# A change to a kernel

A Trainium2 kernel in raw Bass. Each change is traced through the code before it is run; then its result is given, and at the end why.

## The inputs

From the reference program:

~~~python
kernel_name = 'mk_macaron_d1_jaxref_r4_1d248c'
_drawn_inputs = setup_inputs
def setup_inputs(seed: int=0):
    np.random.seed(seed)
    _w = jnp.asarray
    def _L0_attn_setup():
        import jax, jax.numpy as jnp
        import numpy as np
        import math
        B, S, D = (4, 512, 256)
        H = 16
        HD = D // H
        DL = 64
        LAMBDA_DECAY = 0.01
        key = jax.random.key(seed)
        ks = jax.random.split(key, 8)
        sc = lambda fan_in: 1.0 / math.sqrt(fan_in)
        return {'x': jax.random.normal(ks[0], (B, S, D), dtype=jnp.float32), 'W_q': jax.random.normal(ks[1], (D, D), dtype=jnp.float32) * sc(D), 'W_k': jax.random.normal(ks[2], (D, D), dtype=jnp.float32) * sc(D), 'W_v': jax.random.normal(ks[3], (D, D), dtype=jnp.float32) * sc(D), 'W_o': jax.random.normal(ks[4], (D, D), dtype=jnp.float32) * sc(D), 'W_down_kv': jax.random.normal(ks[5], (D, DL), dtype=jnp.float32) * sc(D), 'W_up_k': jax.random.normal(ks[6], (DL, D), dtype=jnp.float32) * sc(DL), 'W_up_v': jax.random.normal(ks[7], (DL, D), dtype=jnp.float32) * sc(DL)}
    _L0_attn_in = _L0_attn_setup()
    def _L0_ffn_setup():
        import jax, jax.numpy as jnp
        import numpy as np
        EMBED = 256
        NUM_EXPERTS = 8
        TOP_K = 2
        key = jax.random.key(seed)
        ks = jax.random.split(key, 6)
        scale = EMBED ** (-0.5)
        return {'x': jax.random.normal(ks[0], (4, 1024, EMBED), jnp.float32), 'router_w': jax.random.normal(ks[1], (EMBED, NUM_EXPERTS), jnp.float32) * scale, 'router_b': jnp.zeros((NUM_EXPERTS,), jnp.float32), 'we_gate': jax.random.normal(ks[2], (NUM_EXPERTS, EMBED, EMBED), jnp.float32) * scale, 'we_up': jax.random.normal(ks[3], (NUM_EXPERTS, EMBED, EMBED), jnp.float32) * scale, 'we_down': jax.random.normal(ks[4], (NUM_EXPERTS, EMBED, EMBED), jnp.float32) * scale}
    _L0_ffn_in = _L0_ffn_setup()
    _d = {'L0_attn_x': _L0_attn_in['x'], 'L0_attn_W_q': _L0_attn_in['W_q'], 'L0_attn_W_k': _L0_attn_in['W_k'], 'L0_attn_W_v': _L0_attn_in['W_v'], 'L0_attn_W_o': _L0_attn_in['W_o'], 'L0_attn_W_down_kv': _L0_attn_in['W_down_kv'], 'L0_attn_W_up_k': _L0_attn_in['W_up_k'], 'L0_attn_W_up_v': _L0_attn_in['W_up_v'], 'L0_ffn_router_w': _L0_ffn_in['router_w'], 'L0_ffn_router_b': _L0_ffn_in['router_b'], 'L0_ffn_we_gate': _L0_ffn_in['we_gate'], 'L0_ffn_we_up': _L0_ffn_in['we_up'], 'L0_ffn_we_down': _L0_ffn_in['we_down']}
    _x0 = _d['L0_attn_x']
    _d['L0_attn_x'] = jax.random.normal(jax.random.fold_in(jax.random.key(seed), 1), (16, 1024, 256), dtype=_x0.dtype)
    del _x0
    return _d
def setup_inputs(seed=0):
    import zlib
    import numpy as np
    out = dict(_drawn_inputs(seed))
    spreads = {'L0_ffn_router_b': (0.0, 0.1)}
    factors = {}
    for name, (base, spread) in spreads.items():
        noise = np.random.default_rng([zlib.crc32(name.encode()), seed]).standard_normal(out[name].shape)
        drawn = base * np.exp(spread * noise) if base else spread * noise
        out[name] = jnp.asarray(drawn.astype(out[name].dtype))
    for name, factor in factors.items():
        out[name] = (out[name] * factor).astype(out[name].dtype)
    return out
~~~

## The kernel

This version passes the check below. Parts that the changes do not touch are left out, as marked.

~~~python
import concourse.bass as bass
from concourse import mybir
from contextlib import ExitStack
import numpy as np
F32 = mybir.dt.float32
BF16 = mybir.dt.bfloat16
I32 = mybir.dt.int32
U32 = mybir.dt.uint32
ACT = mybir.ActivationFunctionType
ALU = mybir.AluOpType
AX = mybir.AxisListType
D = 256
S = 1024
H = 16
HD = 16
DL = 64
# ... lines 17 to 23 stand in the diff
        self.sem, self.n, self.items, self.seen, self.hold = sem, 0, [], {}, []
    def do(self, f, *after, mark=True):
        waits = []
        after, self.hold = [*self.hold, *after], []
        for tok in after:
            if tok is None:
                continue
            s, v, key = tok
            if self.seen.get(key, 0) < v:
                self.seen[key] = v
                waits.append((s, v))
        tok = None
        if mark:
            self.n += 1
            tok = (self.sem, self.n, id(self.sem))
        self.items.append((waits, f, (self.sem, 1) if mark else None))
        return tok
    def dma(self, stream, out, in_, *after):
        self.do(lambda e: e.dma_start(out, in_), *after, mark=False)
        waits, f, _ = self.items[-1]
        self.items[-1] = (waits, f, (stream.sem, 16))
        return stream.count()
    def last(self):
        return (self.sem, self.n, id(self.sem)) if self.n else None
# ... lines 48 to 54 left out
class Stream:
    def __init__(self, sem):
        self.sem, self.n = sem, 0
    def count(self):
        self.n += 16
        return self.last()
    def last(self):
        return (self.sem, self.n, id(self.sem)) if self.n else None
class Core:
    def __init__(self, nc, ctx):
        self.nc, self.ctx, self.streams = nc, ctx, []
        self.pe, self.dve, self.act, self.pool, self.sp = (
            Queue(self.sem(n)) for n in ("s_pe", "s_dve", "s_act", "s_pool", "s_sp"))
        ps = ctx.enter_context(nc.psum_tensor("psum", [128, 4096], F32))
        self.bank = [ps[:, 512 * i:512 * i + 512] for i in range(8)]
        self.A = self.bank[0:2]
        self.T = [ps[:, 1024:2048], ps[:, 2048:3072]]
        self.V = ps[:, 3072:4096]
# ... lines 73 to 76 left out
    def stream(self, name):
        self.streams.append(Stream(self.sem(name)))
        return self.streams[-1]
    def unit(self, fill, use):
        i = self.a_n % 2
        self.a_n += 1
        tok = fill(self.A[i], self.a_free[i])
        self.a_free[i] = use(self.A[i], tok)
    def meet(self):
        at = [q.last() for q in (self.pe, self.dve, self.act, self.pool, self.sp)]
        at += [s.last() for s in self.streams]
        for q in (self.pe, self.dve, self.act, self.pool, self.sp):
            q.hold = at
    def mm(self, out, lhsT, rhs, *after, start=True, stop=True, mark=True):
        return self.pe.do(lambda e: e.matmul(out, lhsT, rhs, start=start, stop=stop), *after, mark=mark)
    def tr(self, out, in_, ident, *after, mark=True):
        return self.pe.do(lambda e: e.transpose(out, in_, ident), *after, mark=mark)
# ... lines 94 to 98 left out
        self.banks, self.n, self.free = banks, 0, [None] * len(banks)
# ... lines 100 to 103 left out
def moe(c, NT, xin, out, xs, ys, cst, w, begin, tag):
    nc, pe, dve, act, pool, sp = c.nc, c.pe, c.dve, c.act, c.pool, c.sp
    ctx = ExitStack()
    def sb(name, shape, dt=F32):
        return ctx.enter_context(nc.sbuf_tensor(tag + name, shape, dt))
# ... lines 109 to 112 left out
    ident = sb("ident", [128, 128])
# ... lines 114 to 120 left out
    P = sb("P", [128, NT, 2])
    EX = sb("EX", [128, NT, 2])
    M = sb("M", [128, NT, 2])
    XB = 5
    X = sb("X", [128, XB, 4, D])
# ... lines 126 to 136 left out
    base = sb("base", [128, 2, E])
# ... lines 138 to 140 left out
    s_w, s_wb, s_pad = (c.stream(tag + n) for n in ("w", "wb", "pad"))
# ... lines 142 to 157 left out
    NG = NT // 4
# ... lines 159 to 167 left out
    for g in range(NG):
# ... lines 169 to 172 left out
        for t in range(4):
            a2 = dv(lambda e, t=t, z=z: e.bn_aggr(mv[:, z, t, :], st[:, z, t, :]), a)
# ... lines 175 to 191 left out
        i, bank, free = ring.take()
# ... lines 193 to 210 left out
        i, bank, free = ring.take()
# ... lines 212 to 227 left out
        for t in range(4):
            for k in range(2):
# ... lines 230 to 232 left out
                wts, f, _ = pool.items[-1]
# ... lines 234 to 265 left out
    for x in range(E):
        pool.do(lambda e, x=x: e.indirect_dma_start(
            xs, bass.IndirectOffsetOnAxis(ap=padi[:, x:x + 1], axis=0), zero[:], None), padr, mark=False)
        wts, f, _ = pool.items[-1]
# ... lines 270 to 325 left out
    def xload(j):
        def f(e):
            r = e.value_load(tabR[0:1, j:j + 1], min_val=0, max_val=8 * CB - 1)
            return e.dma_start(xg[:, j % NX], xs[bass.ds(r * 128, 128), :])
        sp.do(f, tabs, *quiet, n_tr.get(j - NX), mark=False)
        wts, f, _ = sp.items[-1]
        sp.items[-1] = (wts, f, (s_xg[j % NX].sem, 16))
        xl[j] = s_xg[j % NX].count()
    def trx(j):
        i, bank, free = tx.take()
# ... lines 336 to 338 left out
        tx.free[i] = xtd[j] = act.do(lambda e: e.activation(xgT[:, j % 2], bank[:, 0:256], ACT.Copy), tok, gud.get(j - 2))
    def gate_up(j):
        def f(e):
            r = e.value_load(tabE[0:1, j:j + 1], min_val=0, max_val=E - 1)
            rE[j] = r
            return None
        pe.do(f, tabs, mark=False)
        i, bank, free = gu.take()
# ... lines 347 to 351 left out
        a = act.do(lambda e: e.activation(sg[:, j % 2], bank[:, 0:256], ACT.Silu), tok, hd.get(j - 2), quiet[2])
        hd[j] = gu.free[i] = dv(lambda e: e.tensor_tensor(hb[:, j % 2], sg[:, j % 2], bank[:, 256:512], ALU.mult), a,
                                trh.get(j - 2))
    def trh_(j):
        i, bank, free = th.take()
        for k in range(2):
            tok = c.tr(bank[:, 128 * k:128 * k + 128], hb[:, j % 2, 128 * k:128 * k + 128], ident[:], hd[j], free)
        trh[j] = tok
        th.free[i] = htd[j] = dv(lambda e: e.tensor_copy(hT[:, j % 2], bank[:, 0:256]), tok, dwn.get(j - 2))
    def down(j):
        i, bank, free = yk.take()
        for k in range(2):
            tok = pe.do(lambda e, k=k, bank=bank: e.matmul(
                bank[:, 0:D], hT[:, j % 2, 128 * k:128 * k + 128], wdn[:, k, bass.ds(rE[j] * D, D)],
# ... lines 366 to 368 left out
        cp = (lambda e: e.activation(yb[:, j % NYB], bank[:, 0:D], ACT.Copy)) if j % 2 else (
            lambda e: e.tensor_copy(yb[:, j % NYB], bank[:, 0:D]))
        a = yk.free[i] = eng.do(cp, tok, s_yo[j % NYB].last())
        ydone[j] = sp.dma(s_yo[j % NYB], ys[128 * j:128 * j + 128, :], yb[:, j % NYB], a)
# ... lines 373 to 387 left out
    yall = [s.last() for s in s_yo]
    quiet = [dve.last(), act.last(), pe.last()]
    CBF = 3
    Xc = X[:, 0:CBF]
    Yg = sb("Yg", [128, CBF, 4, 2, D]) if False else None
    Y = sb("Y", [128, CBF, 8, D])
    s_cl = [c.stream(f"{tag}cl{i}") for i in range(CBF)]
    s_cg = [c.stream(f"{tag}cg{i}") for i in range(CBF)]
    s_co = [c.stream(f"{tag}co{i}") for i in range(CBF)]
    last = {}
    for g in range(NG):
        z = g % CBF
        ld = sp.dma(s_cl[z], Xc[:, z], xv[g], *quiet, *yall, s_co[z].last())
        for t in range(4):
            for k in range(2):
                pool.do(lambda e, t=t, k=k, g=g, z=z: e.indirect_dma_start(
                    Y[:, z, 2 * t + k, :], None, ys[0:128 * NB, :],
                    bass.IndirectOffsetOnAxis(ap=yi[:, 4 * g + t, k:k + 1], axis=0)), *yall, rows, last.get(g - CBF), mark=False)
                wts, f, _ = pool.items[-1]
                pool.items[-1] = (wts, f, (s_cg[z].sem, 16))
                got = s_cg[z].count()
        for t in range(4):
            a = dv(lambda e, t=t, z=z, g=g: e.scalar_tensor_tensor(
                Xc[:, z, t], Y[:, z, 2 * t], G[:, 4 * g + t, 0:1], Xc[:, z, t], ALU.mult, ALU.add), ld, got, gates)
        for t in range(4):
            a2 = dv(lambda e, t=t, z=z, g=g: e.scalar_tensor_tensor(
                Xc[:, z, t], Y[:, z, 2 * t + 1], G[:, 4 * g + t, 1:2], Xc[:, z, t], ALU.mult, ALU.add), a)
        last[g] = a2
        sp.dma(s_co[z], ov[g], Xc[:, z], a2)
    ctx.close()
    return [s.last() for s in s_co]
def attention(c, B, x1, x2, parts, mdram, cst, w):
    nc, pe, dve, act, pool, sp = c.nc, c.pe, c.dve, c.act, c.pool, c.sp
    ctx = ExitStack()
    def sb(name, shape, dt=F32):
        return ctx.enter_context(nc.sbuf_tensor("at_" + name, shape, dt))
    qst = sb("qst", [99, NS, 2, S], BF16)
    kst = sb("kst", [99, NS, 2, S], BF16)
    P = sb("P", [128, NP, S])
    NSD = 40
    Sd = sb("Sd", [128, NSD, 128])
    V = sb("V", [128, 2, 8, H, 17])
    XR = sb("XR", [128, 8, D])
# ... lines 431 to 445 stand in the diff
    wo = sb("wo", [128, 2, D])
    wd = sb("wd", [128, 2, DL])
    wuk = sb("wuk", [DL, D])
    wuv = sb("wuv", [DL, D])
    wkT = Ou[:, 0:512].rearrange("p (k d) -> p k d", k=2)
    wkv = sb("wkv", [128, 2, DL])
    st = sb("st", [128, 6])
    mv = sb("mv", [128, 8, 2])
# ... lines 454 to 466 stand in the diff
    s_res = [c.stream(f"at_res{i}") for i in range(2)]
    s_yr = [c.stream(f"at_yr{i}") for i in range(2)]
    def fold(a):
        return a.rearrange("(k p) n -> p k n", p=128)
    for dst, src in ((ident[:], cst["ident"]), (decn[:], cst["decn"]), (decp[:], cst["decp"]),
                     (Dm[:], cst["dm"]), (wq[:], fold(w["q"])), (wk[:], fold(w["k"])),
                     (wkT, fold(w["v"])), (wd[:], fold(w["down"])), (wuk[:], w["upk"]),
                     (wuv[:], w["upv"]), (wo[:], fold(w["o"]))):
        loaded = sp.dma(s_w, dst, src)
    ones_k = dve.do(lambda e: e.memset(kst[96:99, :, :, :], 1.0))
    ones_v = dve.do(lambda e: e.memset(V[:, :, :, :, 16:17], 1.0))
    v0 = dve.do(lambda e: e.memset(c.V, 0.0))
    wsum = dve.do(lambda e: e.tensor_tensor(wk[:], wk[:], wkT, ALU.add), loaded)
    wqs = dve.do(lambda e: e.tensor_scalar_mul(wq[:], wq[:], 1.0 / 16.0), loaded)
    fT = {}
    for i in range(2):
        def fill(bank, free, i=i):
            for j in range(2):
                t = c.tr(bank[:, 128 * j:128 * j + 128], wk[:, i, 128 * j:128 * j + 128], ident[:],
                         wsum, loaded, free)
            return t
        def use(bank, tok, i=i):
            fT[i] = dve.do(lambda e: e.tensor_copy(
                Ou[:, 0:512].rearrange("p (j i q) -> p j i q", j=2, i=2)[:, :, i, :],
                bank[:, 0:256].rearrange("p (j q) -> p j q", j=2)), tok, wsum)
            return fT[i]
        c.unit(fill, use)
    def fill_wkv(bank, free):
        for i in range(2):
            for j in range(2):
                t = c.mm(bank[:, i * DL:(i + 1) * DL], Ou[:, 256 * j + 128 * i:256 * j + 128 * i + 128],
# ... lines 498 to 501 left out
    c.unit(fill_wkv, use_wkv)
    setup = dve.last()
    xdone = {}
    vdone = {}
    pdone = {}
    vread = {}
    def prep(b):
        ld = sp.dma(s_x, XR[:], x1[b].rearrange("(t p) d -> p t d", p=128), pe.last() if b else None)
        for t in range(8):
            s1 = dve.do(lambda e, t=t: e.bn_stats(st[:], XR[:, t, :]), ld, dve.last())
            ag = dve.do(lambda e, t=t: e.bn_aggr(mv[:, t, :], st[:]), s1)
            if t % 3 == 2:
                yield
        a = dve.do(lambda e: e.tensor_scalar_add(ve[:], mv[:, :, 1], EPS), ag)
        a2 = act.do(lambda e: e.activation(sq[:], ve[:], ACT.Sqrt), a)
        a3 = dve.do(lambda e: e.reciprocal(rs[:], sq[:]), a2)
        n1 = dve.do(lambda e: e.tensor_tensor(sq[:], rs[:], rs[:], ALU.mult), a3)
        n2 = dve.do(lambda e: e.tensor_tensor(sq[:], sq[:], ve[:], ALU.mult), n1)
        n3 = dve.do(lambda e: e.tensor_scalar(sq[:], sq[:], -0.5, 1.5, ALU.mult, ALU.add), n2)
        n4 = dve.do(lambda e: e.tensor_tensor(rs[:], rs[:], sq[:], ALU.mult), n3)
        for t in range(8):
            xn = dve.do(lambda e, t=t: e.tensor_scalar(XR[:, t, :], XR[:, t, :], mv[:, t, 0:1], rs[:, t:t + 1],
                                                       ALU.subtract, ALU.mult), n4, ag)
            if t % 4 == 3:
                yield
        xTd = {}
        for ch in range(2):
            for k in range(2):
                def fill(bank, free, ch=ch, k=k):
                    for t in range(4):
                        tok = c.tr(bank[:, 128 * t:128 * t + 128], XR[:, 4 * ch + t, 128 * k:128 * k + 128],
                                   ident[:], xn, free)
                    return tok
                def use(bank, tok, ch=ch, k=k):
                    xTd[ch] = act.do(lambda e: e.activation(xT[:, k, 512 * ch:512 * ch + 512], bank[:], ACT.Copy),
                                     tok, prepd.get(b - 1))
                    return xTd[ch]
                c.unit(fill, use)
                yield
        latd = {}
        for ch in range(2):
            def fill(bank, free, ch=ch):
                for k in range(2):
                    tok = c.mm(bank[0:DL, :], wkv[:, k, :], xT[:, k, 512 * ch:512 * ch + 512], xTd[ch], setup, free,
                               start=(k == 0), stop=(k == 1))
                return tok
            def use(bank, tok, ch=ch):
                latd[ch] = act.do(lambda e: e.activation(lat[:, 512 * ch:512 * ch + 512], bank[0:DL, :], ACT.Copy), tok)
                return latd[ch]
            c.unit(fill, use)
            yield
        for kind in range(2):
            for hf in range(2):
                for ch in range(2):
                    def fill(bank, free):
                        sl = slice(512 * ch, 512 * ch + 512)
                        if kind == 0:
                            for k in range(2):
                                tok = c.mm(bank[:], wq[:, k, 128 * hf:128 * hf + 128], xT[:, k, sl], xTd[ch], wqs, free,
                                           start=(k == 0), stop=(k == 1))
                        else:
                            tok = c.mm(bank[:], wuk[:, 128 * hf:128 * hf + 128], lat[:, sl], latd[ch], free)
# ... lines 564 to 571 stand in the diff
                        dec = (decn, decp)[v]
# ... lines 573 to 594 stand in the diff
                for j in range(2):
                    t = 2 * t2 + j
                    tok = c.mm(bank[:, 256 * j:256 * j + 256], lat[:, 128 * t:128 * t + 128], wuv[:], latd[t // 4], free)
                return tok
            def use(bank, tok):
                vdone[b] = act.do(lambda e, t2=t2, b=b: e.activation(
                    V[:, b % 2, 2 * t2:2 * t2 + 2, :, 0:16],
                    bank[:].rearrange("p (t h d) -> p t h d", t=2, h=H), ACT.Copy), tok, vread.get(b - 2))
                return vdone[b]
            c.unit(fill, use)
            yield
        prepd[b] = pe.last()
    prepd = {}
    st_pool = {}
    stfree = {}
    filled = {}
    qpat = ((0, 48), (48, 80), (80, 96))
    NH = B * H
    def fill_stack(n):
        b, h = divmod(n, H)
        s = n % NS
        free = tdone.get((n - NS) // 4) if n >= NS else None
        more = [*pdone[b], free]
        src = parts[b % 2]
        qd = qst[:, s, :, :]
        kd = kst[:, s, :, :]
        for p, (r0, r1) in enumerate(((0, 3), (3, 5), (5, 6))):
            for r in range(r0, r1):
                sp.dma(s_st[s], qd[16 * r:16 * r + 16], src[0, h, p], *more)
        sp.dma(s_st[s], kd[0:48], src[1, h].rearrange("p d v t -> (p d) v t"), *more)
        sp.dma(s_st[s], kd[48:80], src[1, h, 0:2].rearrange("p d v t -> (p d) v t"), *more)
        filled[n] = sp.dma(s_st[s], kd[80:96], src[1, h, 0], *more)
        if h == H - 1:
            stfree[b] = filled[n]
    tdone = {}
    sdfree = [None] * NSD
    sdlist = list(range(NSD))
    sdslot = {}
    sdtok = {}
    mrow = {}
    mdone = {}
    def pieces(t, c0, c1, diag_last):
        out = []
        if diag_last:
            left = [(0, 0, 128 * t, 0), (128 * t, 128 * t + 128, 896 - 128 * t, 1), (896, 128 * t, 128, 0)]
        else:
            left = [(0, 0, 128 * t, 0), (128 * t + 128, 128 * t + 128, 896 - 128 * t, 1)]
        for col, key, n, side in left:
            a, z = max(col, c0), min(col + n, c1)
# ... lines 644 to 654 stand in the diff
                for u in range(2):
                    def fill(bank, free):
                        for col, key, ln, side in pieces(t, 512 * u, 512 * u + 512, True):
                            tok = c.mm(bank[:, col - 512 * u:col - 512 * u + ln],
# ... lines 659 to 755 stand in the diff
                    tok = c.tr(bank[:, 128 * t:128 * t + 128], Ou[:, 512 * ch + 128 * t:512 * ch + 128 * t + 128],
                               ident[:], ev, free)
                wfold["o"] = tok
# ... lines 759 to 851 stand in the diff
    return {
        "tri": (i[:, None] < i[None, :]).astype(np.float32),
# ... lines 854 to 861 stand in the diff
        'L0_attn_W_up_v', 'L0_ffn_router_w', 'L0_ffn_router_b', 'L0_ffn_we_gate', 'L0_ffn_we_up', 'L0_ffn_we_down']
_ROUTE = ("ident", "tri", "misc", "jf")
def program(nc, a, cst, out):
    B = 16
    x, wq, wk, wv, wo, wdn, wuk, wuv, rw, rb, eg, eu, ed = a
    with ExitStack() as ctx:
        c = Core(nc, ctx)
        x1 = nc.dram_tensor("x1", [B, S, D], F32).ap()
        x2 = nc.dram_tensor("x2", [B, S, D], F32).ap()
# ... lines 871 to 877 stand in the diff
            return t.rearrange("b s d -> (b s) d")
        moe(c, B * S // 128, flat(x), flat(x1), xs, ys, cst, we, [], "m1")
        c.meet()
        attention(c, B, x1, x2, parts, mdram, cst, wa)
        c.meet()
        moe(c, B * S // 128, flat(x2), flat(out), xs, ys, cst, we, [], "m2")
        ends = [s.last() for s in c.streams if s.n]
        block = ctx.enter_context(nc.Block())
        @block.sync
        def _(e):
            c.sp.run(e)
            for sem, n, _k in ends:
                e.wait_ge(sem, n)
        @block.scalar
        def _(e):
            c.act.run(e)
        @block.vector
        def _(e):
            c.dve.run(e)
        @block.tensor
        def _(e):
            c.pe.run(e)
        @block.gpsimd
        def _(e):
            c.pool.run(e)
def kernel(**inputs):
# ... lines 904 to 907 left out
    for name in _INS:
        v = np.ascontiguousarray(inputs[name])
        arrays[f"in_{name}"] = v
        args.append(nc.dram_tensor(f"in_{name}", v.shape, mybir.dt.from_np(v.dtype), kind="ExternalInput").ap())
    cst = {}
    for name, v in consts().items():
        arrays[f"const_{name}"] = v
        cst[name] = nc.dram_tensor(f"const_{name}", v.shape, F32, kind="ExternalInput").ap()
    out = nc.dram_tensor("out", (16, S, D), F32, kind="ExternalOutput").ap()
# ... lines 917 to 919 left out
~~~

## The check

Each version is built for the chip and then run in the instruction-level simulator with its race detector on. The run must end, and the outputs must be finite and agree with the reference within bounds. A version can fail by a data race, a semaphore race, a deadlock, NaN or inf, wrong values, a read of memory that it has not written, or a refusal by the build. The simulator fills memory that was never written with NaN and refuses most reads of bytes that still belong to an earlier tile.

## Change 1, to the kernel above

~~~diff
--- before.py
+++ after.py
@@ -17,7 +17,8 @@
 E = 8
 LAM = 0.01
 EPS = 1e-5
-NS = 9
+NS = 10
+FAR = (float(np.exp(LAM * S / 4)), float(np.exp(-LAM * S / 4)))
 NP = 6
 class Queue:
     def __init__(self, sem):
@@ -431,15 +432,14 @@
     xT = sb("xT", [128, 2, S])
     lat = sb("lat", [DL, S])
     pt = sb("pt", [128, 2, 3, 512], BF16)
-    qf = sb("qf", [128, 512])
-    qv = sb("qv", [128, 2, 512])
+    qf = sb("qf", [128, 2, 512])
     OT = sb("OT", [128, 8, D])
     OF = sb("OF", [128, 2, 512])
     Ou = sb("Ou", [128, S])
     res = sb("res", [128, 2, D])
     ident = sb("ident", [128, 128])
-    decn = sb("decn", [128, S])
-    decp = sb("decp", [128, S])
+    decn = sb("decn", [128, 512])
+    decp = sb("decp", [128, 512])
     Dm = sb("Dm", [128, 128])
     wq = sb("wq", [128, 2, D])
     wk = sb("wk", [128, 2, D])
@@ -454,13 +454,14 @@
     ve = sb("ve", [128, 8])
     sq = sb("sq", [128, 8])
     rs = sb("rs", [128, 8])
-    mx = sb("mx", [128, 2, 4, 8, 3])
-    m = sb("m", [128, 2, 32])
-    mT = sb("mT", [32, 128])
-    mTr = sb("mTr", [32, 128])
-    mp = sb("mp", [32, 3, 128], BF16)
+    mx = sb("mx", [128, 4, 8, 3])
+    m = sb("m", [128, 4, 8])
+    mT = sb("mT", [8, 2, 128])
+    mTr = sb("mTr", [8, 2, 128])
+    mp = sb("mp", [8, 2, 3, 128], BF16)
     rc = sb("rc", [128, 4, 4])
-    s_w, s_x, s_m, s_y = (c.stream("at_" + n) for n in ("w", "x", "m", "y"))
+    s_w, s_x = (c.stream("at_" + n) for n in ("w", "x"))
+    s_m = [c.stream(f"at_m{i}") for i in range(2)]
     s_pt = [c.stream(f"at_pt{i}") for i in range(2)]
     s_st = [c.stream(f"at_st{i}") for i in range(NS)]
     s_mr = [c.stream(f"at_mr{i}") for i in range(NS)]
@@ -564,8 +565,11 @@
                         return tok
                     def use(bank, tok):
                         prev = st_pool.get("q")
-                        st_pool["f"] = act.do(lambda e: e.activation(qf[:], bank[:], ACT.Copy), tok, prev)
+                        for v in range(2):
+                            st_pool["f"] = act.do(lambda e, v=v, far=far: e.activation(
+                                qf[:, v], bank[:], ACT.Copy, scale=far[v]), tok, prev)
                         return st_pool["f"]
+                    far = (FAR[ch], FAR[1 - ch])
                     c.unit(fill, use)
                     yield
                     for v in range(2):
@@ -573,22 +577,20 @@
                         z = v
                         dd = st_pool.get(("d", z))
                         a = pool.do(lambda e, v=v, dec=dec, ch=ch: e.tensor_tensor(
-                            qv[:, v, :], qf[:], dec[:, 512 * ch:512 * ch + 512], ALU.mult), st_pool["f"], dve.last(), loaded,
-                            st_pool.get(("c", z)))
-                        a1 = dve.do(lambda e, v=v, z=z: e.tensor_copy(pt[:, z, 0, :], qv[:, v, :]), a, dd)
+                            qf[:, v], qf[:, v], dec[:], ALU.mult), st_pool["f"], loaded, st_pool.get(("c", z)))
                         yield
-                        a2 = pool.do(lambda e, v=v, z=z: e.tensor_tensor(qv[:, v, :], qv[:, v, :], pt[:, z, 0, :], ALU.subtract),
+                        a1 = dve.do(lambda e, v=v, z=z: e.tensor_copy(pt[:, z, 0, :], qf[:, v, :]), a, dd)
+                        a2 = pool.do(lambda e, v=v, z=z: e.tensor_tensor(qf[:, v, :], qf[:, v, :], pt[:, z, 0, :], ALU.subtract),
                                      a1)
-                        a3 = dve.do(lambda e, v=v, z=z: e.tensor_copy(pt[:, z, 1, :], qv[:, v, :]), a2)
                         yield
-                        a4 = pool.do(lambda e, v=v, z=z: e.tensor_tensor(pt[:, z, 2, :], qv[:, v, :], pt[:, z, 1, :],
+                        a3 = dve.do(lambda e, v=v, z=z: e.tensor_copy(pt[:, z, 1, :], qf[:, v, :]), a2)
+                        a4 = pool.do(lambda e, v=v, z=z: e.tensor_tensor(pt[:, z, 2, :], qf[:, v, :], pt[:, z, 1, :],
                                                                        ALU.subtract), a3)
                         st_pool[("c", z)] = a4
                         st_pool["q"] = a4
                         for p in range(3):
                             dst = parts[b % 2, kind, 8 * hf:8 * hf + 8, p, :, v, 512 * ch:512 * ch + 512]
                             st_pool[("d", z)] = sp.dma(s_pt[z], dst, pt[:, z, p, :], a4, stfree.get(b - 2))
-                        yield
         pdone[b] = [s_pt[0].last(), s_pt[1].last()]
         for t2 in range(4):
             def fill(bank, free):
@@ -644,11 +646,11 @@
             if z > a:
                 out.append((a, key + a - col, z - a, side))
         return out
-    def s_pass(g):
-        z = g % 2
-        for hh in range(4):
-            n = 4 * g + hh
-            s = n % NS
+    def s_stream():
+        late = []
+        for n in range(NH):
+            s, z = n % NS, n % 4
+            assert n in filled
             for t in range(8):
                 slot = sdlist.pop(0)
                 sdslot[(n, t)] = slot
@@ -659,97 +661,118 @@
                                        qst[0:96, s, side, 128 * t:128 * t + 128],
                                        kst[0:96, s, 1 - side, key:key + ln], filled[n], free)
                         return tok
-                    def use(bank, tok):
+                    def use(bank, tok, s=s, z=z, t=t, slot=slot):
                         if u == 0:
-                            return dve.do(lambda e, hh=hh, t=t: e.tensor_reduce(
-                                mx[:, z, hh, t, 0:1], bank[:, 0:512], op=ALU.max, axis=AX.X), tok, mdone.get(g - 2))
-                        dve.do(lambda e, hh=hh, t=t: e.tensor_reduce(
-                            mx[:, z, hh, t, 1:2], bank[:, 0:384], op=ALU.max, axis=AX.X), tok, mdone.get(g - 2))
-                        sdtok[(n, t)] = dve.do(lambda e, hh=hh, t=t, slot=slot: e.tensor_tensor_reduce(
+                            return dve.do(lambda e: e.tensor_reduce(
+                                mx[:, z, t, 0:1], bank[:, 0:512], op=ALU.max, axis=AX.X), tok, mdone.get(n - 4))
+                        dve.do(lambda e: e.tensor_reduce(
+                            mx[:, z, t, 1:2], bank[:, 0:384], op=ALU.max, axis=AX.X), tok)
+                        sdtok[(n, t)] = dve.do(lambda e: e.tensor_tensor_reduce(
                             out=Sd[:, slot, :], in0=bank[:, 384:512], in1=Dm[:], scale=1.0, scalar=-3.0e38,
-                            op0=ALU.mult, op1=ALU.max, accum_out=mx[:, z, hh, t, 2:3]), tok, sdfree[slot], loaded)
+                            op0=ALU.mult, op1=ALU.max, accum_out=mx[:, z, t, 2:3]), tok, sdfree[slot], loaded)
                         return sdtok[(n, t)]
                     c.unit(fill, use)
+                    sdone[0] += 1
                     yield
-        mdone[g] = dve.do(lambda e: e.tensor_reduce(m[:, z, :], mx[:, z].rearrange("p h t k -> p (h t) k"),
-                                                   op=ALU.max, axis=AX.X), dve.last(), sdtok.get(("mfree", g - 2)))
-        for hh in range(4):
-            for t in range(8):
-                n = 4 * g + hh
-                slot = sdslot[(n, t)]
-                i = 8 * hh + t
-                sdtok[(n, t)] = pool.do(lambda e, slot=slot, i=i: e.tensor_tensor(
-                    Sd[:, slot, :], Sd[:, slot, :], m[:, z, i:i + 1].to_broadcast([128, 128]), ALU.subtract), mdone[g])
-        sdtok[("mfree", g)] = sdtok[(n, 7)]
-        def fill(bank, free):
-            return c.tr(bank[0:32, 0:128], m[:, z, :], ident[:], mdone[g], free)
-        def use(bank, tok):
-            return dve.do(lambda e: e.tensor_scalar_mul(mT[:], bank[0:32, 0:128], -1.0), tok, pool.last())
-        mtr = {}
-        def fill2(bank, free):
-            mtr[0] = fill(bank, free)
-            return mtr[0]
-        c.unit(fill2, use)
-        yield
-        t0 = dve.last()
-        t1 = dve.do(lambda e: e.tensor_copy(mp[:, 0, :], mT[:]), t0, s_m.last())
-        t2 = dve.do(lambda e: e.tensor_tensor(mTr[:], mT[:], mp[:, 0, :], ALU.subtract), t1)
-        t3 = dve.do(lambda e: e.tensor_copy(mp[:, 1, :], mTr[:]), t2)
-        t4 = dve.do(lambda e: e.tensor_tensor(mp[:, 2, :], mTr[:], mp[:, 1, :], ALU.subtract), t3)
-        sdtok[("mfree", g)] = sdtok[("mfree", g)]
-        wr = sp.dma(s_m, mdram[z].rearrange("c h t -> h c t").rearrange("h c (t q) -> (h t) c q", q=128)
-                    if False else mdram[z], mp[:], t4, mrow.get(("r", g - 2)))
-        for hh in range(4):
-            n = 4 * g + hh
-            s = n % NS
+                if late and t in (0, 1, 2):
+                    late.pop(0)()
+            late = maxima(n)
+        for f in late:
+            f()
+    def maxima(n):
+        s, z = n % NS, n % 4
+        mdone[n] = dve.do(lambda e: e.tensor_reduce(m[:, z, :], mx[:, z], op=ALU.max, axis=AX.X),
+                          sdtok[(n, 7)], mread.get(n - 4))
+        for t in range(8):
+            slot = sdslot[(n, t)]
+            sdtok[(n, t)] = pool.do(lambda e, slot=slot, t=t: e.tensor_tensor(
+                Sd[:, slot, :], Sd[:, slot, :], m[:, z, t:t + 1].to_broadcast([128, 128]), ALU.subtract), mdone[n])
+        mread[n] = sdtok[(n, 7)]
+        y = n % 2
+        t0 = {}
+        def turn():
+            def fill(bank, free):
+                mt = c.tr(bank[0:8, 0:128], m[:, z, :], ident[:], mdone[n], free)
+                mreadpe[n] = mt
+                return mt
+            def use(bank, tok):
+                t0[0] = dve.do(lambda e: e.tensor_scalar_mul(mT[:, y], bank[0:8, 0:128], -1.0), tok)
+                return t0[0]
+            c.unit(fill, use)
+        def split():
+            t1 = dve.do(lambda e: e.tensor_copy(mp[:, y, 0, :], mT[:, y]), t0[0], wrote.get(n - 2))
+            t2 = dve.do(lambda e: e.tensor_tensor(mTr[:, y], mT[:, y], mp[:, y, 0, :], ALU.subtract), t1)
+            t3 = dve.do(lambda e: e.tensor_copy(mp[:, y, 1, :], mTr[:, y]), t2)
+            t0[1] = dve.do(lambda e: e.tensor_tensor(mp[:, y, 2, :], mTr[:, y], mp[:, y, 1, :], ALU.subtract), t3)
+        def send():
+            wrote[n] = sp.dma(s_m[y], mdram[z], mp[:, y], t0[1], mrow.get(n - 4))
             for v in range(2):
                 mrow[n] = sp.dma(s_mr[s], qst[96:99, s, v, :].rearrange("c (t q) -> c t q", q=128),
-                                 mdram[z, 8 * hh:8 * hh + 8].rearrange("t c q -> c t q"), wr,
-                                 tdone.get((n - NS) // 4) if n >= NS else None)
-                for_r = mrow[n]
-            mrow[("r", g)] = for_r
-        mrow[("all", g)] = [mrow[4 * g + hh] for hh in range(4)]
+                                 mdram[z].rearrange("t c q -> c t q"), wrote[n], free_of(n))
+        return [turn, split, send]
+    def free_of(n):
+        return tdone[(n - NS) // 4] if n >= NS else None
+    mread, mreadpe, wrote = {}, {}, {}
+    sdone = [0]
     pfree = [None] * NP
-    pn = [0]
     tfree = [None, None]
-    tn = [0]
     pvfree = [v0]
-    def t_pass(g):
+    late_work = []
+    def t_stream():
+        pn = tn = 0
+        ready, bufs = [], []
+        for g in range(NH // 4):
+            for kb in range(8):
+                for hh in range(4):
+                    n = 4 * g + hh
+                    s = n % NS
+                    i = tn % 2
+                    tn += 1
+                    bank = c.T[i]
+                    for u in range(2):
+                        for col, q0, ln, side in pieces(kb, 512 * u, 512 * u + 512, False):
+                            c.mm(bank[:, col:col + ln], kst[0:99, s, side, 128 * kb:128 * kb + 128],
+                                 qst[0:99, s, 1 - side, q0:q0 + ln], filled[n], mrow[n], ones_k, tfree[i], mark=False)
+                    slot = sdslot[(n, kb)]
+                    tok = c.tr(bank[:, 128 * kb:128 * kb + 128], Sd[:, slot, :], ident[:], sdtok[(n, kb)], tfree[i])
+                    sdfree[slot] = tok
+                    sdlist.append(slot)
+                    pi = pn % NP
+                    pn += 1
+                    ex = act.do(lambda e, pi=pi, bank=bank: e.activation(P[:, pi, :], bank, ACT.Exp), tok, pfree[pi])
+                    tfree[i] = ex
+                    bufs.append((pi, ex))
+                    if kb == 7 and hh == 3:
+                        tdone[g] = tok
+                    yield g
+                    if ready and hh == 0:
+                        pv_half(*ready, 0)
+                    if ready and hh == 1:
+                        pv_half(*ready, 1)
+                        if ready[1] == 7:
+                            finish(ready[0])
+                        ready = []
+                ready, bufs = [g, kb, bufs], []
+        pv_half(*ready, 0)
+        pv_half(*ready, 1)
+        finish(ready[0])
+    def pv_half(g, kb, pv, ch):
         b = g // 4
-        pv = []
-        for kb in range(8):
-            bufs = []
-            for hh in range(4):
-                n = 4 * g + hh
-                s = n % NS
-                i = tn[0] % 2
-                tn[0] += 1
-                bank = c.T[i]
-                for u in range(2):
-                    for col, q0, ln, side in pieces(kb, 512 * u, 512 * u + 512, False):
-                        c.mm(bank[:, col:col + ln], kst[0:99, s, side, 128 * kb:128 * kb + 128],
-                             qst[0:99, s, 1 - side, q0:q0 + ln], filled[n], mrow[n], ones_k, tfree[i])
-                slot = sdslot[(n, kb)]
-                tok = c.tr(bank[:, 128 * kb:128 * kb + 128], Sd[:, slot, :], ident[:], sdtok[(n, kb)], tfree[i])
-                sdfree[slot] = tok
-                sdlist.append(slot)
-                pi = pn[0] % NP
-                pn[0] += 1
-                ex = act.do(lambda e, pi=pi, bank=bank: e.activation(P[:, pi, :], bank, ACT.Exp), tok, pfree[pi])
-                tfree[i] = ex
-                bufs.append((pi, ex))
-                yield
-                if len(pv) == 4 and hh == 1:
-                    emit_pv(g, b, kb - 1, pv)
-                    pv = []
-            pv = bufs
-        tdone[g] = pe.last()
-        emit_pv(g, b, 7, pv)
-        pd = pe.last()
-        vread[b] = pd
-        ev = act.do(lambda e: e.activation(Ou[:], c.V, ACT.Copy), pd, wfold["o"])
+        for hh in range(4):
+            pi, ex = pv[hh]
+            h = (4 * g + hh) % H
+            tok = c.mm(c.V[32 * hh:32 * hh + 17, 512 * ch:512 * ch + 512], V[:, b % 2, kb, h, :],
+                       P[:, pi, 512 * ch:512 * ch + 512], ex, vdone[b], ones_v, pvfree[0],
+                       start=(kb == 0), stop=(kb == 7))
+            if ch == 1:
+                pfree[pi] = tok
+    def finish(g):
+        vread[g // 4] = pe.last()
+        ev = act.do(lambda e: e.activation(Ou[:], c.V, ACT.Copy), pe.last(), wfold["o"])
         pvfree[0] = ev
-        yield
+        late_work.append(normed(g, ev))
+    def normed(g, ev):
+        b = g // 4
         for ch in range(2):
             def fill(bank, free):
                 for t in range(4):
@@ -759,93 +782,88 @@
                 return tok
             def use(bank, tok):
                 v4 = bank[:].rearrange("p (t h x) -> p t h x", t=4, h=4)
-                r1 = dve.do(lambda e, v4=v4: e.reciprocal(rc[:], v4[:, :, :, 16]), tok, dve.last())
+                r1 = dve.do(lambda e, v4=v4: e.reciprocal(rc[:], v4[:, :, :, 16]), tok, wfold.get("rc"))
                 g4 = 64 * (g % 4)
-                return dve.do(lambda e, v4=v4, ch=ch, g4=g4: e.tensor_tensor(
+                wfold["rc"] = dve.do(lambda e, v4=v4, ch=ch, g4=g4: e.tensor_tensor(
                     OT[:, 4 * ch:4 * ch + 4, g4:g4 + 64].rearrange("p t (h x) -> p t h x", h=4),
                     v4[:, :, :, 0:16], rc[:].rearrange("p t (h o) -> p t h o", o=1).to_broadcast([128, 4, 4, 16]),
                     ALU.mult), r1, wfold.get("otr"))
+                return wfold["rc"]
             c.unit(fill, use)
             yield
-        if g % 4 == 3:
-            otd = dve.last()
-            for ch in range(2):
-                ofd = None
-                for k in range(2):
-                    def fill(bank, free):
-                        for t in range(4):
-                            tok = c.tr(bank[:, 128 * t:128 * t + 128], OT[:, 4 * ch + t, 128 * k:128 * k + 128],
-                                       ident[:], otd, free)
-                        wfold["otr"] = tok
-                        return tok
-                    def use(bank, tok):
-                        wfold["of"] = act.do(lambda e, k=k: e.activation(OF[:, k, :], bank[:], ACT.Copy), tok, wfold.get("pj"))
-                        return wfold["of"]
-                    c.unit(fill, use)
-                    yield
-                for t in range(4):
-                    tt = 4 * ch + t
-                    r = tt % 2
-                    ld = sp.dma(s_res[r], res[:, r, :], x1[b, 128 * tt:128 * tt + 128, :], s_yr[r].last())
-                    def fill(bank, free):
-                        for k in range(2):
-                            tok = c.mm(bank[:, 0:D], OF[:, k, 128 * t:128 * t + 128], wo[:, k, :], wfold["of"], free,
-                                       start=(k == 0), stop=(k == 1))
-                        wfold["pj"] = tok
-                        return tok
-                    def use(bank, tok):
-                        rr = dve.do(lambda e, r=r: e.tensor_tensor(res[:, r, :], bank[:, 0:D], res[:, r, :], ALU.add), tok, ld)
-                        sp.dma(s_yr[r], x2[b, 128 * tt:128 * tt + 128, :], res[:, r, :], rr)
-                        return rr
-                    c.unit(fill, use)
-                    yield
+        if g % 4 < 3:
+            return
+        otd = wfold["rc"]
+        for ch in range(2):
+            for k in range(2):
+                def fill(bank, free):
+                    for t in range(4):
+                        tok = c.tr(bank[:, 128 * t:128 * t + 128], OT[:, 4 * ch + t, 128 * k:128 * k + 128],
+                                   ident[:], otd, free)
+                    wfold["otr"] = tok
+                    return tok
+                def use(bank, tok):
+                    wfold["of"] = act.do(lambda e, k=k: e.activation(OF[:, k, :], bank[:], ACT.Copy), tok, wfold.get("pj"))
+                    return wfold["of"]
+                c.unit(fill, use)
+                yield
+            for t in range(4):
+                tt = 4 * ch + t
+                r = tt % 2
+                ld = sp.dma(s_res[r], res[:, r, :], x1[b, 128 * tt:128 * tt + 128, :], s_yr[r].last())
+                def fill(bank, free):
+                    for k in range(2):
+                        tok = c.mm(bank[:, 0:D], OF[:, k, 128 * t:128 * t + 128], wo[:, k, :], wfold["of"], free,
+                                   start=(k == 0), stop=(k == 1))
+                    wfold["pj"] = tok
+                    return tok
+                def use(bank, tok):
+                    rr = dve.do(lambda e, r=r: e.tensor_tensor(res[:, r, :], bank[:, 0:D], res[:, r, :], ALU.add), tok, ld)
+                    sp.dma(s_yr[r], x2[b, 128 * tt:128 * tt + 128, :], res[:, r, :], rr)
+                    return rr
+                yield
+                c.unit(fill, use)
+                yield
     wfold = {"o": setup}
-    def emit_pv(g, b, kb, pv):
-        for ch in range(2):
-            for hh in range(4):
-                pi, ex = pv[hh]
-                h = (4 * g + hh) % H
-                tok = c.mm(c.V[32 * hh:32 * hh + 17, 512 * ch:512 * ch + 512], V[:, b % 2, kb, h, :],
-                           P[:, pi, 512 * ch:512 * ch + 512], ex, vdone[b], ones_v, pvfree[0],
-                           start=(kb == 0), stop=(kb == 7))
-                if ch == 1:
-                    pfree[pi] = tok
     for _ in prep(0):
         pass
-    for n in range(min(NS, 8)):
-        fill_stack(n)
-    nfill = min(NS, 8)
-    for _ in s_pass(0):
+    nf = 0
+    while nf < min(NS, NH):
+        if nf // H not in pdone:
+            break
+        fill_stack(nf)
+        nf += 1
+    ss = s_stream()
+    LEAD = 8
+    while sdone[0] < min(2 * (32 + LEAD), 16 * NH):
+        next(ss)
+    gp, gb = None, 1
+    step = 0
+    for g in t_stream():
+        if step % 32 == 0:
+            while nf < min(NH, 4 * g + NS):
+                while nf // H not in pdone:
+                    next(gp)
+                fill_stack(nf)
+                nf += 1
+        if gp is None and gb < B and g >= 4 * gb - 5 and step % 32 >= 8:
+            gp = prep(gb)
+        if gp is not None and next(gp, 1) == 1:
+            gp, gb = None, gb + 1
+        next(ss, None)
+        if late_work and (gp is None or step % 2) and next(late_work[0], 1) == 1:
+            late_work.pop(0)
+        step += 1
+        next(ss, None)
+    for _ in ss:
         pass
-    NG = NH // 4
-    gp = None
-    for g in range(NG):
-        tp = t_pass(g)
-        spass = s_pass(g + 1) if g + 1 < NG else iter(())
-        if g % 4 == 0:
-            gp = prep(g // 4 + 1) if g // 4 + 1 < B else iter(())
-        lim = min(NH, 4 * g + NS)
-        step = 0
-        for _ in tp:
-            while nfill < lim and nfill // H in pdone:
-                fill_stack(nfill)
-                nfill += 1
-            next(spass, None)
-            next(spass, None)
-            next(gp, None)
-            step += 1
-        for _ in spass:
+    for w_ in late_work:
+        for _ in w_:
             pass
-        if g % 4 == 2:
-            for _ in gp:
-                pass
-        while nfill < lim and nfill // H in pdone:
-            fill_stack(nfill)
-            nfill += 1
     ctx.close()
     return [s.last() for s in s_yr]
 def consts():
-    t = np.arange(S, dtype=np.float64) - (S / 2 - 0.5)
+    t = np.arange(S, dtype=np.float64) - (S / 4 - 0.5)
     i = np.arange(128, dtype=np.float64)
     e = np.arange(E, dtype=np.float32)
     misc = np.concatenate([np.tile(e, (128, 1)), np.tile(e * CAP, (128, 1)), i[:, None]], 1).astype(np.float32)
@@ -854,8 +872,8 @@
         "misc": misc,
         "jf": np.arange(NBLK, dtype=np.float32)[None, :],
         "ident": np.eye(128, dtype=np.float32),
-        "decn": np.tile(np.exp(-LAM * t).astype(np.float32), (128, 1)),
-        "decp": np.tile(np.exp(LAM * t).astype(np.float32), (128, 1)),
+        "decn": np.tile(np.exp(-LAM * t[:512]).astype(np.float32), (128, 1)),
+        "decp": np.tile(np.exp(LAM * t[:512]).astype(np.float32), (128, 1)),
         "dm": np.exp(np.minimum(0.0, 2 * LAM * (i[:, None] - i[None, :]))).astype(np.float32),
     }
 _INS = ['L0_attn_x', 'L0_attn_W_q', 'L0_attn_W_k', 'L0_attn_W_v', 'L0_attn_W_o', 'L0_attn_W_down_kv', 'L0_attn_W_up_k',
@@ -871,7 +889,7 @@
         xs = nc.dram_tensor("xs", [E * CAP, D], F32).ap()
         ys = nc.dram_tensor("ys", [NBLK * 128, D], F32).ap()
         parts = nc.dram_tensor("parts", [2, 2, H, 3, HD, 2, S], BF16).ap()
-        mdram = nc.dram_tensor("mdram", [2, 32, 3, 128], BF16).ap()
+        mdram = nc.dram_tensor("mdram", [4, 8, 3, 128], BF16).ap()
         we = {"rw": rw, "rb": rb, "g": eg, "u": eu, "d": ed}
         wa = {"q": wq, "k": wk, "v": wv, "o": wo, "down": wdn, "upk": wuk, "upv": wuv}
         def flat(t):
~~~

### Trace

1. Hunks in order.
 - `NS` 9→10, new `FAR`.
 - `qf` gains a v axis and `qv` goes. `decn`/`decp` shrink to 512 columns.
 - `mx`, `m`, `mT`, `mTr`, `mp` become per head. `s_m` becomes two streams and `s_y` goes.
 - prep: ACT writes two scaled copies, Pool multiplies in place, yields move.
 - `s_pass` becomes `s_stream` + `maxima`; `t_pass` becomes `t_stream`, `pv_half`, `finish`, `normed`. The driver loop is rewritten.
 - consts are centred on S/4 and cut to 512; `mdram` is [4,8,3,128].

2. Space, bytes per partition.
 - qst and kst 40960 each: 81920. P 24576: 106496. Sd 20480: 126976. V 17408: 144384. XR 8192, xT 8192, lat 4096: 164864. pt 6144, qf 4096: 175104.
 - OT 8192, OF 4096, Ou 4096, res 2048: 193536. ident 512, dec pair 4096, Dm 512: 198656. wq, wk, wo 6144: 204800. wd 512, wuk and wuv 2048, wkv 512: 207872.
 - st 24, mv 64, ve/sq/rs 96, mx 384, m 128, mT 1024, mTr 1024, mp 1536, rc 64: 212216.
 - The Trainium skill's SBUF page gives about 208 KiB usable, 212992. 776 bytes remain, so small padding fits.

3. Decay algebra. The old factor for decn was exp(-LAM(t-511.5)). With t = 512ch + t', it equals exp(-LAM(t'-255.5)) times exp(-LAM(512ch-256)). For ch=0 that is exp(2.56) = FAR[0]; for ch=1 it is FAR[1], so v=0 takes `FAR[ch]`. v=1 has the opposite sign and takes `FAR[1 - ch]`. `S / 4 - 0.5` = 255.5 agrees. `far` is assigned before `c.unit` calls `use`.

4. Does removing `dve.last()` from the Pool multiply open a race on qf? DVE's a1 and a3 read qf[:, v]. a2 waits a1, a3 waits a2, a4 waits a3. The next ACT write waits `prev`, the v=1 a4, which also follows v=0's a4. The multiply waits `st_pool["f"]`, the second ACT copy. In-place Pool steps have a DVE wait between them, each on the previous Pool result. pt is rewritten by a1 after `dd`; a3 and a4 follow that. All ordered.

5. S lead. One unit is half a tile and the first loop runs 80, so 40 tiles, heads 0..4, popping exactly 40 slots. Each T step appends a slot before `next(ss)` starts a tile, so `sdlist.pop(0)` never meets an empty list. In block g, S covers heads 4g+5..4g+8, and fills reach 4g+9. `assert n in filled` holds in block 0 (5..8, filled to 9), block 30, and at the end, where NH caps it.

6. Is `mrow[n]` present when T asks? Head 4g+3 sends after tile 2 of head 4g+4, by unit 64g+71. Block g starts at unit 64g+80. Block 0: 71 against 80. Block 63: S has exhausted and `for f in late` has run. Present.

7. Stack reuse. Filling n in block g needs `(n-10)//4` = at most g-1, and `tdone[g-1]` is set before that block's first yield. `free_of(n)` for n up to 4g+8 also indexes at most g-1. PE matmuls complete in program order by the Trainium skill's TensorE page, so the last transpose's token covers the unmarked matmuls.

8. `mreadpe` is never awaited. Can DVE overwrite m[:, z] while PE transposes it for n-4? The mT evacuation of n-4 on DVE waited for that PE transpose, and stands before the new reduce on DVE's queue. Pool's reads are covered by `mread.get(n - 4)`. mx reuse waits `mdone.get(n - 4)`. mT and mTr at n-2 were read before DVE's self-wait on `sdtok[(n, 7)]`. mp waits `wrote.get(n - 2)`; mdram[z] waits both mrow DMAs of n-4.

9. Shapes there: transposing [128,8] gives [8,128]; mT[:, y] is [8,128]. mp[:, y] and mdram[z] are [8,3,128], then "t c q -> c t q" gives [3,8,128], as the qst view. Row t holds tile t's maxima. Legal on each engine.

10. P with 6 slots. Row k takes 0..3; the next row's hh=0 takes 4, then `pv_half(...,0)`; hh=1 takes 5, then `pv_half(...,1)` sets pfree for 0..3; hh=2 takes 0 with its token known. Group ends carry `ready` over identically. c.V is restarted only after `pvfree[0] = ev`, and the four heads sit in separate quadrants, so their start flags do not clear each other.

11. V overwrite by prep(b). The final PV of batch b-2 is emitted at block 4b-4, step 2, through `finish`. prep(b) starts at block 4b-5, step 8. Yields before its V writes: 2+2+4+2+8·5 = 50, so the first V write comes at step 58, block 4b-4 step 26. `vread.get(b - 2)` is final by then. pdone[b] also exists well before block 4b-2 needs it.

12. parts overwrite: `stfree[b-2]` names only the last head's stream. The other heads' fills were awaited by PE S matmuls, all of batch b-2 already emitted at block 4b-5; prep's transposes come later on PE, and a4 depends on them. Covered.

13. Ou and late work. `finish(g+1)` needs normed(g)'s two Ou units emitted. Ordinary groups need 3 nexts in 32 steps. A g%4==3 group needs 23; with prep active on odd steps it does about 14 by step 30 and spills into the next block, but its Ou units came first. The following group's units then still precede its successor's finish. The list is served in order, so OT, OF and `otr` tokens are those intended. rc waits `wfold["rc"]`; otd is the last such token.

14. Deadlock and semaphores. Every token waited on was made by an item emitted earlier, so no cycle forms. s_m[y], s_mr[s], s_pt[z] are awaited at full totals, and their next increments sit behind the consumers. The stream count grows only by one or two. Names in closures are bound before the generators run; s_y has no remaining printed use.

15. Weighing: no fault found. The riskiest accesses are V[b % 2] under the looser schedule, closed by `vread.get(b - 2)` with the count in step 11, and the unawaited `mreadpe`, closed by the mT evacuation's wait on `tok`. Remaining doubt is the 776 spare bytes. A pass is forecast.

Verdict before the run: it passes the check (chance of passing: 86 in 100).

### Result

The version passed the check.

## Why change 1 passed

A near version was refused by the build:

~~~text
AssertionError: ran out of SBUF while allocating tensor at_mT (dt.float32[8, 2, 128]); need 1024B, have 160B (base=229184, top=229344)
  line 939, in kernel: program(nc, args, cst, out.rearrange("b s d -> b s d"))
  line 903, in program: attention(c, B, x1, x2, parts, mdram, cst, wa)
  line 460, in attention: mT = sb("mT", [8, 2, 128])
  line 424, in sb: return ctx.enter_context(nc.sbuf_tensor("at_" + name, shape, dt))
~~~

From that version to this one (the hunks that bear on the fault; one other is left out):

~~~diff
--- before.py
+++ after.py
@@ -434,5 +434,4 @@
     pt = sb("pt", [128, 2, 3, 512], BF16)
     qf = sb("qf", [128, 2, 512])
-    qv = sb("qv", [128, 2, 512])
     OT = sb("OT", [128, 8, D])
     OF = sb("OF", [128, 2, 512])
@@ -579,12 +578,12 @@
                         dd = st_pool.get(("d", z))
                         a = pool.do(lambda e, v=v, dec=dec, ch=ch: e.tensor_tensor(
-                            qv[:, v, :], qf[:, v], dec[:], ALU.mult), st_pool["f"], loaded, st_pool.get(("c", z)))
+                            qf[:, v], qf[:, v], dec[:], ALU.mult), st_pool["f"], loaded, st_pool.get(("c", z)))
                         yield
-                        a1 = dve.do(lambda e, v=v, z=z: e.tensor_copy(pt[:, z, 0, :], qv[:, v, :]), a, dd)
-                        a2 = pool.do(lambda e, v=v, z=z: e.tensor_tensor(qv[:, v, :], qv[:, v, :], pt[:, z, 0, :], ALU.subtract),
+                        a1 = dve.do(lambda e, v=v, z=z: e.tensor_copy(pt[:, z, 0, :], qf[:, v, :]), a, dd)
+                        a2 = pool.do(lambda e, v=v, z=z: e.tensor_tensor(qf[:, v, :], qf[:, v, :], pt[:, z, 0, :], ALU.subtract),
                                      a1)
                         yield
-                        a3 = dve.do(lambda e, v=v, z=z: e.tensor_copy(pt[:, z, 1, :], qv[:, v, :]), a2)
-                        a4 = pool.do(lambda e, v=v, z=z: e.tensor_tensor(pt[:, z, 2, :], qv[:, v, :], pt[:, z, 1, :],
+                        a3 = dve.do(lambda e, v=v, z=z: e.tensor_copy(pt[:, z, 1, :], qf[:, v, :]), a2)
+                        a4 = pool.do(lambda e, v=v, z=z: e.tensor_tensor(pt[:, z, 2, :], qf[:, v, :], pt[:, z, 1, :],
                                                                        ALU.subtract), a3)
                         st_pool[("c", z)] = a4
~~~

The place closest to breaking is SBUF space. The change doubles `qf` to `[128, 2, 512]`, makes each stack ten deep with `NS = 10`, and keeps the 40 `Sd` slots. What keeps it in bounds is the absence of `qv`: Pool multiplies in place with `qf[:, v], qf[:, v], dec[:], ALU.mult`.

The near version keeps `qv = sb("qv", [128, 2, 512])`, which is 2·512·4 = 4096 bytes per partition. Its build stops at `at_mT` with base=229184 and top=229344: 160 bytes free, 1024 needed. Without `qv` the base there is 225088. `mT`, `mTr`, `mp` and `rc` need 1024 + 1024 + 1536 + 64 = 3648 bytes, ending at 228736, so 608 bytes remain. The deciding rule is the allocator's limit, given by the message; the shapes come from the code.

In-place use stays safe because ACT's next write waits on `prev`, the last `a4`, and `a1`, `a2`, `a3`, `a4` each wait on the one before. The near diff has one more hunk, which is not printed. No run shows what that edit alone does.

The trace in hindsight. The forecast was right. Step 2 decided space and step 4 the in-place ordering. Step 2's "776 bytes remain", repeated in step 15 as "776 spare bytes", is false: the message's base less 4096, plus 3648, leaves 608 under the top of 229344. The raw sum 212216 recounts correctly; the allocator's base, top and padding account for the 168-byte difference. The pass settles the space doubt. Recounting the lead (40 tiles), the 71 against 80 units, the 50 yields before V, and the 23 nexts of a closing group finds them right. The V reuse of step 11 and the `mreadpe` question of step 8 are closed by the code, and the passing run agrees.

To carry over. When a change enlarges or adds on-chip buffers near the SBUF limit, add up every tensor in bytes per partition, and for a scratch buffer merged in place check that the next writer waits on the last reader.
